# A change to a kernel

A Trainium2 kernel in Tile for eight cores. Each change is traced through the code before it is run; then its result is given, and at the end why.

## The inputs

From the reference program:

~~~python
kernel_name = 'mk_vit_tower_cls_d1_tok_img1024_r4_543267'
~~~

The reference program's inputs, by name, type and shape, before any split over the cores:

~~~text
x: bfloat16 [32, 3, 96, 96]
cls_tok: bfloat16 [1, 1, 256]
L0_tok_cls_token: bfloat16 [1, 1, 256]
L0_tok_cls_pos_embedding: bfloat16 [1, 1, 256]
L0_tok_ln1_g: bfloat16 [768]
L0_tok_ln1_b: bfloat16 [768]
L0_tok_W: bfloat16 [768, 256]
L0_tok_bias: bfloat16 [256]
L0_tok_ln2_g: bfloat16 [256]
L0_tok_ln2_b: bfloat16 [256]
L0_attn_W: bfloat16 [768, 256]
L0_attn_b: bfloat16 [768]
L0_ffn_centroids: bfloat16 [8, 256]
L0_ffn_ln_g: bfloat16 [8, 256]
L0_ffn_ln_b: bfloat16 [8, 256]
L0_ffn_w1: bfloat16 [8, 1024, 256]
L0_ffn_b1: bfloat16 [8, 1024]
L0_ffn_w2: bfloat16 [8, 256, 1024]
L0_ffn_b2: bfloat16 [8, 256]
~~~

## The kernel

This version passes the check below.

~~~python
import numpy as np
import ml_dtypes
from concourse import mybir
import concourse.bass as bass
BF = mybir.dt.bfloat16
F32 = mybir.dt.float32
FR = mybir.dt.float32r
F16 = mybir.dt.float16
OP = mybir.AluOpType
ACTF = mybir.ActivationFunctionType
AX = mybir.AxisListType
G8 = [list(range(8))]
CORES = ("core_a", "core_b", "hbm")
EPS = 1e-5
CAP = 48
NB = CAP // 16
T = 38
def input_shard_spec():
    return {
        "x": (CORES, None, None, None),
        "L0_ffn_ln_g": (CORES, None),
        "L0_ffn_ln_b": (CORES, None),
        "L0_ffn_w1": (CORES, None, None),
        "L0_ffn_b1": (CORES, None),
        "L0_ffn_w2": (CORES, None, None),
        "L0_ffn_b2": (CORES, None),
    }
def _consts():
    pos = np.arange(36)
    hy, wx = pos // 6, pos % 6
    omega = (1.0 / np.float32(10000.0) ** (np.arange(64, dtype=np.float32) / np.float32(63))).astype(np.float32)
    xx = wx[:, None].astype(np.float32) * omega[None]
    yy = hy[:, None].astype(np.float32) * omega[None]
    pe36 = np.concatenate([np.sin(xx), np.cos(xx), np.sin(yy), np.cos(yy)], 1)
    pe = np.zeros((128, 256), np.float32)
    t_of = np.arange(128) % 64
    i_of = np.arange(128) // 64
    valid = t_of < T
    for i in range(2):
        pe[64 * i + 2:64 * i + 38] = pe36
    nd = np.zeros((2, 128), np.float32)
    for b in range(2):
        nd[b] = valid & ((t_of >= 2) | ((b == 0) & (i_of == 0)))
    dup = lambda b, p: t_of[p] < 2 and not (b == 0 and i_of[p] == 0)
    L = np.zeros((3, 128, 128), np.float32)
    for li, (bs, bd) in enumerate(((0, 0), (0, 1), (1, 1))):
        for p in range(128):
            if not valid[p]:
                continue
            if dup(bd, p):
                if t_of[p] == 1 and bs == 0:
                    L[li, 0, p] = 1.0
                continue
            for q in range(128):
                if nd[bs, q] and (bs < bd or q < p):
                    L[li, q, p] = 1.0
    mask = np.zeros((128, T), np.float32)
    maskt = np.zeros((128, T), np.float32)
    delta = np.zeros((128, T), np.float32)
    s_of = np.arange(T)
    for p in range(128):
        t = t_of[p]
        if t < T:
            mask[p] = np.where(s_of > t, -1e30, 0.0)
            maskt[p] = np.where(t > s_of, -1e30, 0.0)
            delta[p, t] = 1.0
    bones = (i_of[:, None] == i_of[None, :]).astype(np.float32)
    ind = np.zeros((128, 384), np.float32)
    patch = (t_of >= 2) & valid
    ind[0, 0:128] = 1.0
    ind[1, 128:256] = patch
    ind[2, 256:384] = patch
    ind[3, 256:384] = t_of == 0
    ind[4, 256:384] = t_of == 1
    ind[5, 256:384] = t_of == 1
    pe_hi = pe.astype(ml_dtypes.bfloat16).astype(np.float32)
    pe_lo = pe - pe_hi
    row0 = np.zeros((128, 256), np.float32)
    row0[0, 0:128] = 1.0
    row0[0, 128:256] = ~valid
    e256 = np.tile(256.0 * np.arange(8), (128, 1))
    cb = np.concatenate([np.eye(128), ind, pe_hi, pe_lo, row0, mask, maskt, delta, bones, L[0], L[1], L[2], nd[0][:, None], nd[1][:, None], e256], 1)
    kmask = np.zeros((128, 4), np.float32)
    for p in range(128):
        kmask[p, (p % 64) // 16] = 1.0
    cf = np.concatenate([kmask, (nd.T - 1.0) * 1e4, np.tile(8.0 - np.arange(8), (128, 1)), np.eye(128)], 1)
    io = np.tile((256 * np.arange(8)[:, None] + np.arange(CAP)[None]).reshape(-1), (128, 1))
    return cb.astype(ml_dtypes.bfloat16), cf.astype(np.float32), io.astype(np.float16)
def kernel(tc, ins, outs):
    nc = tc.nc
    ET = mybir.EngineType
    with tc.sbuf_pool(name="sb", bufs=1) as pool, tc.psum_pool(name="ps", bufs=8) as pp:
        with tc.manual_schedule(engines={ET.PE, ET.DVE, ET.Activation}):
            _body(tc, nc, ins, outs, pool, pp)
def _body(tc, nc, ins, outs, pool, pp):
    ins = {k: v[(slice(None),) * len(v.shape)] for k, v in ins.items()}
    out = outs[0][:, :, :]
    cb_np, cf_np, io_np = _consts()
    cb_d = nc.inline_tensor(cb_np, name="cbf")
    cf_d = nc.inline_tensor(cf_np, name="cf32")
    io_d = nc.inline_tensor(io_np, name="cio")
    V, S, P, PE, Y = nc.vector, nc.scalar, nc.gpsimd, nc.tensor, nc.sync
    R2 = range(2)
    def sb(shape, dt, name):
        return pool.tile(shape, dt, name=name)
    def ps1(shape, dt, name):
        return pp.tile(shape, dt, name=name, tag="g")
    xt = sb([72, 16, 96], BF, "xt")
    xw = sb([72, 6, 16, 16], BF, "xw")
    idb = sb([128, 128], BF, "idb")
    W = sb([128, 2, 3, 256], BF, "W")
    NCB = cb_np.shape[1]
    cb = sb([128, NCB - 128], BF, "cb")
    cf = sb([128, cf_np.shape[1]], F32, "cf")
    io = sb([128, 8 * CAP], F16, "io")
    wq = sb([128, 6, 256], BF, "wq")
    w1 = sb([128, 8, 256], BF, "w1")
    w2 = sb([128, 2, 1024], BF, "w2")
    gb1 = sb([128, 2, 2, 3], BF, "gb1")
    vec = sb([6, 256], BF, "vec")
    rows = sb([128, 1024], BF, "rows")
    cen = sb([8, 256], BF, "cen")
    fgb = sb([128, 2, 2], BF, "fgb")
    fb1 = sb([128, 8], BF, "fb1")
    zb = sb([128, 128], BF, "zb")
    onesr = sb([128, 128], FR, "onesr")
    xT = sb([128, 6, 4, 64], FR, "xT")
    xsq = sb([128, 6, 4, 64], FR, "xsq")
    gW = sb([128, 6, 258], FR, "gW")
    V.memset(zb[:], 0.0)
    V.memset(rows[:], 0.0)
    S.dma_start(out=idb[:], in_=cb_d[:, 0:128])
    Y.dma_start(out=xt[:], in_=ins["x"].rearrange("b c (h p) w -> (b c h) p w", p=16))
    S.dma_start(out=gb1[:, 0], in_=ins["L0_tok_ln1_g"].rearrange("(a q c) -> q a c", a=2, c=3))
    Y.dma_start(out=W[:], in_=ins["L0_tok_W"].rearrange("(a q c) d -> q a c d", a=2, c=3))
    S.dma_start(out=gb1[:, 1], in_=ins["L0_tok_ln1_b"].rearrange("(a q c) -> q a c", a=2, c=3))
    S.preload_act_table_set("natural_log_exp_and_others")
    Y.dma_start(out=cb[:], in_=cb_d[:, 128:NCB])
    for j, (nm_, ap) in enumerate((("L0_tok_bias", None), ("L0_tok_ln2_g", None), ("L0_tok_ln2_b", None), ("cls_tok", 0), ("L0_tok_cls_token", 0), ("L0_tok_cls_pos_embedding", 0))):
        P.dma_start(out=vec[j:j + 1], in_=ins[nm_].unsqueeze(0) if ap is None else ins[nm_][0])
    Y.dma_start(out=wq[:], in_=ins["L0_attn_W"].rearrange("(n p) c -> p n c", p=128))
    Y.dma_start(out=rows[0:1, 0:768], in_=ins["L0_attn_b"].unsqueeze(0))
    Y.dma_start(out=cf[:], in_=cf_d[:, :])
    Y.dma_start(out=fgb[:, 0, :], in_=ins["L0_ffn_ln_g"][0].rearrange("(n p) -> p n", p=128))
    Y.dma_start(out=fgb[:, 1, :], in_=ins["L0_ffn_ln_b"][0].rearrange("(n p) -> p n", p=128))
    Y.dma_start(out=w1[:], in_=ins["L0_ffn_w1"][0].rearrange("(n p) d -> p n d", p=128))
    Y.dma_start(out=cen[:], in_=ins["L0_ffn_centroids"])
    Y.dma_start(out=w2[:], in_=ins["L0_ffn_w2"][0].rearrange("(n p) f -> p n f", p=128))
    Y.dma_start(out=io[:], in_=io_d[:, :])
    Y.dma_start(out=fb1[:], in_=ins["L0_ffn_b1"][0].rearrange("(n p) -> p n", p=128))
    Y.dma_start(out=rows[0:1, 768:1024], in_=ins["L0_ffn_b2"])
    o = 0
    def cut(n):
        nonlocal o
        o += n
        return cb[:, o - n:o]
    ind = cut(384)[0:6]
    peh, pel = cut(256), cut(256)
    e0 = cut(128)
    inv0 = cut(128)
    mask, maskt, delta = cut(T), cut(T), cut(T)
    bones = cut(128)
    Lm = [cut(128) for _ in range(3)]
    ndc = [cut(1), cut(1)]
    e256 = cut(8)
    kmask = cf[:, 0:4]
    ndb = cf[:, 4:6]
    e8 = cf[:, 6:14]
    idf = cf[:, 14:142]
    xTp = xT[:].rearrange("p c b t -> p (c b) t")
    xsp = xsq[:].rearrange("p c b t -> p (c b) t")
    V.memset(xTp[:, :, 0:2].bitcast(F32), 0.0)
    V.memset(xTp[:, :, 38:64].bitcast(F32), 0.0)
    V.memset(xsp[:, :, 0:2].bitcast(F32), 0.0)
    V.memset(onesr[:].bitcast(F32), 1.0)
    V.memset(gW[:, :, 256:258].bitcast(F32), 1.0)
    epst = sb([128, 2], F32, "epst")
    V.memset(epst[:, 0:1], EPS)
    V.memset(epst[:, 1:2], EPS * EPS)
    P.memset(xsp[:, :, 38:64].bitcast(F32), 0.0)
    Vt = [sb([128, 16, 17], BF, f"Vt{b}") for b in R2]
    pat = sb([128, 16, 17], BF, "pat")
    P.memset(pat[:], 0.0)
    P.memset(pat[0:1, :, 16:17], 1.0)
    for b in R2:
        P.memset(Vt[b][:, :, 16:17], 1.0)
    wi = [0]
    def warm(n):
        d = ps1([128, 128], F32, f"warm{wi[0]}")
        wi[0] += 1
        for _ in range(n):
            PE.matmul(d[:], lhsT=zb[:], rhs=zb[:], start=True, stop=True)
    warm(26)
    xps = [ps1([128, 3, 4, 36], F32, f"xps{a}") for a in range(2)]
    xtv = xt[:].rearrange("q p (w z) -> q w p z", w=6)
    V.tensor_copy(xw[:, 0:3], xtv[:, 0:3])
    V.tensor_copy(xw[:, 3:6], xtv[:, 3:6])
    g1f = sb([128, 6], F32, "g1f")
    S.copy(g1f[:], gb1[:, 0].rearrange("p a c -> p (a c)"))
    Wv = W[:].rearrange("p a c d -> p (a c) d")
    b1f = gb1[:, 1].rearrange("p a c -> p (a c)")
    for a in range(2):
        for w in range(6):
            PE.matmul(xps[a][:, :, :, w::6].rearrange("p c b h -> p b c h"), lhsT=xw[:, w, a * 8:a * 8 + 8].rearrange("q p z -> q (p z)"),
                      rhs=idb[0:72, 0:72], start=True, stop=True)
    def gwv(k):
        V.tensor_scalar(gW[:, k, 0:256], Wv[:, k], g1f[:, k:k + 1], None, OP.mult)
    def gws(k):
        S.activation(gW[:, k, 0:256], Wv[:, k], ACTF.Copy, scale=g1f[:, k:k + 1])
    def xte(k):
        V.tensor_copy(xT[:, 3 * k:3 * k + 3, :, 2:38], xps[k][:])
    def xse(k):
        S.activation(xsq[:, 3 * k:3 * k + 3, :, 2:38], xps[k][:], ACTF.Square)
    gwv(0), gwv(1), xte(0), gwv(2), xte(1)
    gws(3), gws(4), gws(5), xse(0), xse(1)
    ccp = ps1([128, 256], F32, "ccp")
    cbP = ccp[:]
    for k in range(6):
        PE.matmul(cbP, lhsT=b1f[:, k:k + 1].broadcast_to([128, 128]), rhs=Wv[:, k], start=(k == 0), stop=False)
    def rsq(dst, var, eps=None, scale=1.0, bias=0.0):
        S.activation(dst, var, ACTF.Ln, bias=epst[:, 0:1] if eps is None else eps, scale=scale)
        S.activation(dst, dst, ACTF.Exp, scale=-0.5, bias=bias)
    def each(shape, dt, name):
        return [sb(shape, dt, f"{name}{b}") for b in R2]
    F = [128, 256]
    C1 = [128, 1]
    nm, msq, var, r1, r2, ra = (each(C1, F32, n) for n in ("nm", "msq", "var", "r1", "r2", "ra"))
    u, z, wg, h, att, h1 = (each(F, F32, n) for n in ("u", "z", "wg", "h", "att", "hh"))
    st = [[sb([128, 6], F32, f"st{s}{b}") for b in R2] for s in range(3)]
    mv = [[sb([128, 2], F32, f"mv{s}{b}") for b in R2] for s in range(2)]
    xs0 = each(F, BF, "xs0")
    xsT = each([128, 2, 128], BF, "xsT")
    q = each([128, 2, 128], BF, "q")
    km = each([128, 4, 2, 128], BF, "km")
    yps, xp, qp, kp, vp = {}, {}, {}, {}, {}
    qps = ps1([128, 2, 2], F32, "qps")
    def xTb(t, k, b):
        return t[:, k, 2 * b:2 * b + 2].rearrange("p i t -> p (i t)")
    def pe_y(b):
        yps[b] = ps1([128, 258], F32, f"yps{b}")
        for k in range(6):
            PE.matmul(yps[b][:], lhsT=xTb(xT, k, b), rhs=gW[:, k], start=(k == 0), stop=(k == 5))
    def pe_q(b):
        for k in range(6):
            PE.matmul(qps[:, b], lhsT=xTb(xsq, k, b), rhs=onesr[:, 0:2], start=(k == 0), stop=(k == 5))
    csp = ps1([128, 256], F32, "csp")
    for k in range(6):
        PE.matmul(csp[:], lhsT=onesr[:], rhs=gW[:, k, 0:256], start=(k == 0), stop=(k == 5))
    csb = sb([128, 256], F32, "csb")
    S.copy(csb[:], csp[:])
    pe_y(0)
    pe_q(0)
    PE.matmul(cbP, lhsT=ind[:, 0:128], rhs=vec[:], start=False, stop=True)
    pe_y(1)
    pe_q(1)
    gbp = ps1([128, 2, 256], F32, "gbp")
    PE.matmul(gbp[:, 0], lhsT=ind[:, 128:256], rhs=vec[:], start=True, stop=True)
    PE.matmul(gbp[:, 1], lhsT=ind[:, 256:384], rhs=vec[:], start=True, stop=False)
    PE.matmul(gbp[:, 1], lhsT=idb[:], rhs=peh, start=False, stop=False)
    PE.matmul(gbp[:, 1], lhsT=idb[:], rhs=pel, start=False, stop=True)
    WT = sb([128, 2, 768], BF, "WT")
    wps = []
    for c in R2:
        wps.append(ps1([128, 768], BF, f"wps{c}"))
        for n in range(6):
            PE.transpose(wps[c][:, n * 128:(n + 1) * 128], wq[:, n, c * 128:(c + 1) * 128], idb[:])
    drep = sb([128, T, 8], BF, "drep")
    P.tensor_copy(drep[:], delta.unsqueeze(2).broadcast_to([128, T, 8]))
    fgf = sb([128, 2], F32, "fgf")
    P.tensor_copy(fgf[:], fgb[:, 0])
    fb1f = sb([128, 8], F32, "fb1f")
    w1u = sb([128, 2, 1024], BF, "w1u")
    w1T = sb([128, 2, 1024], BF, "w1T")
    w2T = sb([128, 8, 256], BF, "w2T")
    wp1, wp2 = {}, {}
    def pe_w1(c):
        wp1[c] = ps1([128, 1024], BF, f"w1p{c}")
        for n in range(8):
            PE.transpose(wp1[c][:, n * 128:(n + 1) * 128], w1[:, n, c * 128:(c + 1) * 128], idb[:])
    def pe_w2(hh):
        wp2[hh] = ps1([128, 4, 256], BF, f"w2p{hh}")
        for n in range(4):
            for c in range(2):
                PE.transpose(wp2[hh][:, n, c * 128:(c + 1) * 128], w2[:, c, (hh * 4 + n) * 128:(hh * 4 + n + 1) * 128], idb[:])
    def v_ln1(b):
        V.tensor_scalar(nm[b][:], yps[b][:, 256:257], -1.0 / 768, None, OP.mult)
        V.tensor_tensor(msq[b][:], nm[b][:], nm[b][:], OP.mult)
        V.scalar_tensor_tensor(var[b][:], qps[:, b, 0:1], 1.0 / 768, msq[b][:], OP.mult, OP.subtract)
        V.tensor_scalar(var[b][:], var[b][:], 0.0, None, OP.max)
    def v_u(b):
        V.scalar_tensor_tensor(u[b][:], csb[:], nm[b][:], yps[b][:, 0:256], OP.mult, OP.add)
    def v_z(b):
        V.scalar_tensor_tensor(z[b][:], u[b][:], r1[b][:], cbP, OP.mult, OP.add)
    def v_bn(s, b, t):
        V.bn_stats(st[s][b][:], t)
        V.bn_aggr(mv[s][b][:], st[s][b][:])
    def v_w(b):
        V.scalar_tensor_tensor(wg[b][:], z[b][:], mv[0][b][:, 0:1], gbp[:, 0], OP.subtract, OP.mult)
    def v_h(b):
        V.scalar_tensor_tensor(h[b][:], wg[b][:], r2[b][:], gbp[:, 1], OP.mult, OP.add)
    def v_xs0(b):
        V.tensor_scalar(xs0[b][:], h[b][:], mv[1][b][:, 0:1], ra[b][:], OP.subtract, OP.mult)
    v_ln1(0)
    v_u(0)
    rsq(r1[0][:], var[0][:])
    v_z(0)
    v_ln1(1)
    v_bn(0, 0, z[0][:])
    rsq(r1[1][:], var[1][:])
    v_u(1)
    rsq(r2[0][:], mv[0][0][:, 1:2])
    S.copy(WT[:, 0], wps[0][:])
    v_z(1)
    v_w(0)
    v_h(0)
    v_bn(0, 1, z[1][:])
    rsq(r2[1][:], mv[0][1][:, 1:2])
    v_bn(1, 0, h[0][:])
    rsq(ra[0][:], mv[1][0][:, 1:2])
    S.copy(WT[:, 1], wps[1][:])
    v_w(1)
    v_h(1)
    v_xs0(0)
    v_bn(1, 1, h[1][:])
    rsq(ra[1][:], mv[1][1][:, 1:2])
    v_xs0(1)
    def pe_xp(b):
        xp[b] = ps1([128, 2, 128], BF, f"xp{b}")
        for c in range(2):
            PE.transpose(xp[b][:, c], xs0[b][:, c * 128:(c + 1) * 128], idb[:])
        S.copy(xsT[b][:], xp[b][:])
    def pe_qkv(b):
        kp[b] = ps1([128, 2, 128], F32, f"kp{b}")
        qp[b] = ps1([128, 2, 128], F32, f"qp{b}")
        for n in (2, 3, 0, 1):
            dst = (qp if n < 2 else kp)[b][:, n % 2]
            PE.matmul(dst, lhsT=rows[:, n * 128:(n + 1) * 128], rhs=e0, start=True, stop=False)
            for c in range(2):
                PE.matmul(dst, lhsT=WT[:, c, n * 128:(n + 1) * 128], rhs=xsT[b][:, c], start=False, stop=(c == 1))
        vp[b] = ps1([128, 256], F32, f"vp{b}")
        PE.matmul(vp[b][:], lhsT=e0, rhs=rows[:, 512:768], start=True, stop=False)
        for c in range(2):
            PE.matmul(vp[b][:], lhsT=xsT[b][:, c], rhs=WT[:, c, 512:768], start=False, stop=(c == 1))
        S.activation(km[b][:, 0], kp[b][:], ACTF.Copy, scale=kmask[:, 0:1])
        V.tensor_scalar(km[b][:, 2], kp[b][:], kmask[:, 2:3], None, OP.mult)
        S.activation(km[b][:, 1], kp[b][:], ACTF.Copy, scale=kmask[:, 1:2])
        V.tensor_scalar(km[b][:, 3], kp[b][:], kmask[:, 3:4], None, OP.mult)
        S.copy(q[b][:], qp[b][:])
        S.copy(Vt[b][:, :, 0:16], vp[b][:].rearrange("p (h d) -> p h d", d=16))
    def sc_w1(c):
        P.tensor_scalar(w1T[:, c], w1u[:, c], fgf[:, c:c + 1], None, OP.mult)
    pe_w1(0)
    pe_xp(0)
    pe_qkv(0)
    pe_xp(1)
    pe_qkv(1)
    S.copy(w1u[:, 0], wp1[0][:])
    sc_w1(0)
    mrep = mask.unsqueeze(1).broadcast_to([128, 8, T])
    mtrep = maskt.unsqueeze(1).broadcast_to([128, 8, T])
    sps, stp, negm, Dm, PT = {}, {}, {}, {}, {}
    def pe_S(b, r):
        rs = slice(64 * r, 64 * r + 64)
        t = sps[b, r] = ps1([128, 304], F32, f"sps{b}{r}")
        PE.matmul(t[:], lhsT=idb[:], rhs=mrep, start=True, stop=False, skip_group_check=True)
        for hf in range(2):
            for i in range(2):
                os_ = slice(64 * i, 64 * i + 64)
                PE.matmul(t[os_, hf * 152:hf * 152 + 152], lhsT=q[b][rs, hf, os_], rhs=km[b][rs, :, hf, 64 * i:64 * i + T],
                          start=False, stop=(hf == 1), skip_group_check=True)
    def v_D(b, r):
        negm[b, r] = sb([128, 8], BF, f"negm{b}{r}")
        V.tensor_reduce(negm[b, r][:], sps[b, r][:].rearrange("p (a s) -> p a s", s=T), AX.X, OP.max, negate=True)
        Dm[b, r] = sb([128, T, 8], BF, f"D{b}{r}")
        V.tensor_tensor(Dm[b, r][:], drep[:], negm[b, r][:].unsqueeze(1).broadcast_to([128, T, 8]), OP.mult)
    def pe_ST(b, r):
        rs = slice(64 * r, 64 * r + 64)
        t = stp[b, r] = ps1([128, 304], F32, f"stp{b}{r}")
        PE.matmul(t[:], lhsT=idb[:], rhs=mtrep, start=True, stop=False, skip_group_check=True)
        for hf in range(2):
            for i in range(2):
                os_ = slice(64 * i, 64 * i + 64)
                for v in range(4):
                    PE.matmul(t[os_, hf * 152 + v * T:hf * 152 + (v + 1) * T], lhsT=km[b][rs, v, hf, os_], rhs=q[b][rs, hf, 64 * i:64 * i + T],
                              start=False, stop=False, skip_group_check=True)
    def pe_D(b, r):
        t = stp[b, r]
        PE.matmul(t[:], lhsT=bones, rhs=Dm[b, r][:].rearrange("p t a -> p a t"), start=False, stop=True, skip_group_check=True)
        PT[b, r] = sb([128, 8, T], BF, f"PT{b}{r}")
        S.activation(PT[b, r][:].rearrange("p a t -> p (a t)"), t[:], ACTF.Exp, scale=0.25)
    ops = {}
    def pe_AV(b):
        op = ops[b] = ps1([128, 272], F32, f"op{b}")
        PE.matmul(op[:], lhsT=inv0, rhs=pat[:].rearrange("p h d -> p (h d)"), start=True, stop=False, skip_group_check=True)
        for r in range(2):
            for i in range(2):
                ks = slice(64 * i, 64 * i + T)
                for rem in range(8):
                    hf, v = divmod(rem, 4)
                    hd = hf * 8 + r * 4 + v
                    PE.matmul(op[ks, hd * 17:hd * 17 + 17], lhsT=PT[b, r][ks, rem], rhs=Vt[b][ks, hd], start=False, stop=True, skip_group_check=True)
    rc = each([128, 16], F32, "rc")
    def v_att(b):
        oi = ops[b][:].rearrange("p (h d) -> p h d", d=17)
        V.reciprocal(rc[b][:], oi[:, :, 16])
        V.tensor_tensor(att[b][:].rearrange("p (h d) -> p h d", d=16), oi[:, :, 0:16], rc[b][:].unsqueeze(2).broadcast_to([128, 16, 16]), OP.mult)
        V.tensor_tensor(h1[b][:], h[b][:], att[b][:], OP.add)
    cenm = sb([8, 1], F32, "cenm")
    cenc = sb([8, 256], F32, "cenc")
    cT = sb([128, 2, 8], F32, "cT")
    def cent():
        V.tensor_reduce(cenm[:], cen[:], AX.X, OP.add)
        V.tensor_scalar(cenm[:], cenm[:], 1.0 / 256, None, OP.mult)
        V.tensor_scalar(cenc[:], cen[:], cenm[:], None, OP.subtract)
        cTp = ps1([128, 2, 8], F32, "cTp")
        for c in range(2):
            PE.transpose(cTp[:, c], cenc[:, c * 128:(c + 1) * 128], idf[0:8, 0:8])
        S.copy(cT[:], cTp[:])
    pe_S(0, 0)
    v_D(0, 0)
    pe_S(0, 1)
    pe_ST(0, 0)
    v_D(0, 1)
    pe_D(0, 0)
    pe_w1(1)
    S.copy(w1u[:, 1], wp1[1][:])
    sc_w1(1)
    pe_ST(0, 1)
    pe_S(1, 0)
    pe_D(0, 1)
    v_D(1, 0)
    pe_S(1, 1)
    pe_ST(1, 0)
    v_D(1, 1)
    pe_AV(0)
    pe_D(1, 0)
    pe_ST(1, 1)
    pe_D(1, 1)
    v_att(0)
    cent()
    pe_AV(1)
    mx = sb([128, 2], F32, "mx")
    lv = sb([128, 2, 2], F32, "lv")
    s2 = sb([128, 2], F32, "s2")
    slot = sb([128, 2], F32, "slot")
    hT = each([128, 2, 128], F32, "hT")
    ge = each([128, 8], F32, "ge")
    t1 = each([128, 8], F32, "tt")
    m2 = each(C1, F32, "mm")
    ns2 = each(C1, F32, "ns2")
    oh = each([128, 8], BF, "oh")
    Pm = each([128, 8 * CAP], BF, "Pm")
    xn = each(F, BF, "xn")
    base = each(F, F32, "base")
    hp, rawp, posp = {}, {}, {}
    def pe_hT(b):
        hp[b] = ps1([128, 2, 128], F32, f"hp{b}")
        for c in range(2):
            PE.transpose(hp[b][:, c], h1[b][:, c * 128:(c + 1) * 128], idf)
        S.copy(hT[b][:], hp[b][:])
    def pe_raw(b):
        rawp[b] = ps1([128, 8], F32, f"rawp{b}")
        for c in range(2):
            PE.matmul(rawp[b][:], lhsT=hT[b][:, c], rhs=cT[:, c], start=(c == 0), stop=(c == 1))
    def v_bn3(b):
        V.bn_stats(st[2][b][:], h1[b][:])
        V.bn_aggr(lv[:, b], st[2][b][:])
    def v_oh(b):
        V.tensor_reduce(mx[:, b:b + 1], rawp[b][:], AX.X, OP.max)
        V.scalar_tensor_tensor(ge[b][:], rawp[b][:], mx[:, b:b + 1], e8, OP.is_ge, OP.mult)
        V.tensor_reduce(m2[b][:], ge[b][:], AX.X, OP.max)
        V.tensor_scalar(oh[b][:], ge[b][:], m2[b][:], None, OP.is_equal)
    def pe_pos(b):
        posp[b] = ps1([128, 8], F32, f"posp{b}")
        PE.matmul(posp[b][:], lhsT=idb[:], rhs=e256, start=True, stop=False)
        if b == 1:
            PE.matmul(posp[b][:], lhsT=Lm[1], rhs=oh[0][:], start=False, stop=False)
        PE.matmul(posp[b][:], lhsT=Lm[2 * b], rhs=oh[b][:], start=False, stop=True)
    def v_slot(b):
        V.tensor_tensor_reduce(out=t1[b][:], in0=oh[b][:], in1=posp[b][:], scale=1.0, scalar=0.0, op0=OP.mult, op1=OP.add, accum_out=slot[:, b:b + 1])
        V.tensor_scalar(Pm[b][:], io[:], slot[:, b:b + 1], None, OP.is_equal)
    def s_rs2(b):
        rsq(s2[:, b:b + 1], lv[:, b, 1:2], eps=epst[:, 1:2], scale=1.0 + EPS, bias=ndb[:, b:b + 1])
    def v_ns2(b):
        V.scalar_tensor_tensor(ns2[b][:], lv[:, b, 0:1], -1.0, s2[:, b:b + 1], OP.mult, OP.mult)
    def s_xn(b):
        S.activation(xn[b][:], h1[b][:], ACTF.Identity, scale=s2[:, b:b + 1], bias=ns2[b][:])
    pe_hT(0)
    v_bn3(0)
    pe_raw(0)
    v_oh(0)
    s_rs2(0)
    v_att(1)
    pe_hT(1)
    v_ns2(0)
    v_bn3(1)
    pe_raw(1)
    pe_pos(0)
    s_xn(0)
    s_rs2(1)
    v_oh(1)
    v_ns2(1)
    pe_pos(1)
    s_xn(1)
    v_slot(0)
    v_slot(1)
    pe_w2(0)
    S.copy(w2T[:, 0:4], wp2[0][:])
    pe_w2(1)
    S.copy(w2T[:, 4:8], wp2[1][:])
    FW = 2 * CAP + 2
    send = sb([128, 8, FW], BF, "send")
    recv = sb([128, 8, FW], BF, "recv")
    ysend = sb([128, NB, 256], BF, "ysend")
    yr = sb([128, NB, 256], BF, "yr")
    fin = each([128, 8, 256], BF, "fin")
    mine = each(F, BF, "mine")
    with tc.collective(replica_groups=G8, shared_outs=[recv[:], yr[:], fin[0][:], fin[1][:]], sems=4) as cc:
        sems = cc.sems
        cntp = ps1([128, 8], F32, "cntp")
        PE.matmul(cntp[:], lhsT=ndc[0].broadcast_to([128, 128]), rhs=oh[0][:], start=True, stop=False)
        PE.matmul(cntp[:], lhsT=ndc[1].broadcast_to([128, 128]), rhs=oh[1][:], start=False, stop=True)
        cmx = sb([128, 1], F32, "cmx")
        V.tensor_reduce(cmx[:], cntp[:], AX.X, OP.max)
        V.tensor_copy(send[:, :, 2 * CAP:FW], cmx[:].unsqueeze(2).broadcast_to([128, 8, 2]))
        for c in range(2):
            dp = ps1([128, 8 * CAP], F32, f"dp{c}")
            for b in range(2):
                PE.matmul(dp[:], lhsT=xn[b][:, c * 128:(c + 1) * 128], rhs=Pm[b][:], start=(b == 0), stop=(b == 1))
            dst = send[:, :, c * CAP:(c + 1) * CAP]
            src = dp[:].rearrange("p (e j) -> p e j", j=CAP)
            if c == 0:
                V.tensor_copy(dst, src)
            else:
                S.copy(dst, src)
        n = cc.remote_dma_broadcast_einops(recv[:], send[:], remote_sem=sems[0], rearrange="R p S f -> S p R f")
        cc.wait_inc(sems[0], n, acquire=[recv[:]])
        b1p = ps1([128, 8], F32, "b1p")
        for f in range(8):
            for c in range(2):
                PE.matmul(b1p[:, f:f + 1], lhsT=w1u[:, c, f * 128:(f + 1) * 128], rhs=fgb[:, 1, c:c + 1], start=(c == 0), stop=(c == 1))
        V.tensor_tensor(fb1f[:], b1p[:], fb1[:], OP.add)
        r3 = sb([128, 2], F32, "r3")
        rsq(r3[:], lv[:, :, 1])
        alpha = sb([128, 2], F32, "alpha")
        V.tensor_tensor(alpha[:], mx[:], r3[:], OP.mult)
        V.tensor_scalar(alpha[:], alpha[:], -80.0, None, OP.max)
        S.activation(alpha[:], alpha[:], ACTF.Exp, scale=-1.0)
        nr3 = sb([128, 2], F32, "nr3")
        V.scalar_tensor_tensor(nr3[:], lv[:, :, 0], -1.0, r3[:], OP.mult, OP.mult)
        V.tensor_scalar(r3[:], r3[:], 1.0, None, OP.add)
        V.tensor_scalar(alpha[:], alpha[:], 1.0, None, OP.add)
        V.reciprocal(alpha[:], alpha[:])
        ptp = ps1([128, 2, NB, 128], BF, "ptp")
        for b in R2:
            for k in range(NB):
                PE.transpose(ptp[:, b, k], Pm[b][:].rearrange("p (q k) -> p k q", k=NB)[:, k], idb[:])
        PmT = sb([128, 2, NB, 128], BF, "PmT")
        V.tensor_copy(PmT[:], ptp[:])
        hid = sb([128, 8, 8, CAP], BF, "hid")
        yp = {}
        def pe_w1f(f):
            fp = ps1([128, 8 * CAP], F32, f"fp{f}")
            for c in range(2):
                PE.matmul(fp[:], lhsT=w1T[:, c, f * 128:(f + 1) * 128], rhs=recv[:, :, c * CAP:(c + 1) * CAP], start=(c == 0), stop=(c == 1))
            hv = hid[:, f].rearrange("p r j -> p (r j)")
            if f % 2 == 0:
                V.tensor_scalar(hv, fp[:], fb1f[:, f:f + 1], 0.0, OP.add, OP.max)
            else:
                S.activation(hv, fp[:], ACTF.Relu, bias=fb1f[:, f:f + 1])
        def pe_y2(k, f):
            if f == 0:
                yp[k] = ps1([128, 256], F32, f"yp{k}")
                PE.matmul(yp[k][:], lhsT=e0, rhs=rows[:, 768:1024], start=True, stop=False)
            PE.matmul(yp[k][:], lhsT=hid[:, f].rearrange("p r j -> p (r j)").rearrange("p (q k) -> p k q", k=NB)[:, k], rhs=w2T[:, f], start=False, stop=(f == 7))
        for f in range(8):
            pe_w1f(f)
            if f >= 3:
                pe_y2(0, f - 3)
        for b in R2:
            S.activation(base[b][:], h1[b][:], ACTF.Identity, scale=r3[:, b:b + 1], bias=nr3[:, b:b + 1])
        for f in range(6):
            pe_y2(1, f)
        for f in range(5, 8):
            pe_y2(0, f)
        V.tensor_copy(ysend[:, 0], yp[0][:])
        for f in range(6, 8):
            pe_y2(1, f)
        S.copy(ysend[:, 1], yp[1][:])
        for f in range(8):
            pe_y2(2, f)
        V.tensor_copy(ysend[:, 2], yp[2][:])
        n = cc.remote_dma_broadcast_einops(yr[:], ysend[:], remote_sem=sems[1], rearrange="R (S a) k d -> S (R a) k d")
        cc.wait_inc(sems[1], n, acquire=[yr[:]])
        ov_ = out.rearrange("(r b i) t d -> b i t r d", i=2, b=2)
        ns = []
        for b in R2:
            fo = ps1([128, 256], F32, f"fo{b}")
            for k in range(NB):
                PE.matmul(fo[:], lhsT=PmT[:, b, k], rhs=yr[:, k], start=(k == 0), stop=(k == NB - 1))
            V.scalar_tensor_tensor(mine[b][:], fo[:], alpha[:, b:b + 1], base[b][:], OP.mult, OP.add)
            ns.append(cc.remote_dma_broadcast_einops(fin[b][:], mine[b][:], remote_sem=sems[2 + b], repeat="R p f -> S p R f"))
        for b in R2:
            cc.wait_inc(sems[2 + b], ns[b], acquire=[fin[b][:]])
            for i in R2:
                Y.dma_start(out=ov_[b, i], in_=fin[b][64 * i:64 * i + T])
~~~

## The check

Each version is built for the chip and then run in the instruction-level simulator with its race detector on. The run must end, and the outputs must be finite and agree with the reference within bounds. A version can fail by a data race, a semaphore race, a deadlock, NaN or inf, wrong values, a read of memory that it has not written, or a refusal by the build. The simulator fills memory that was never written with NaN and refuses most reads of bytes that still belong to an earlier tile. Tile gives a tile its slot at its first write; tiles of one tag take their slots in the order in which the code first writes them, while other ready work may be reordered; a deadlock over slots is found when the kernel is built.

## Change 1, to the kernel above

~~~diff
--- before.py
+++ after.py
@@ -129,9 +129,9 @@
     gW = sb([128, 6, 258], FR, "gW")
     V.memset(zb[:], 0.0)
     V.memset(rows[:], 0.0)
-    S.dma_start(out=idb[:], in_=cb_d[:, 0:128])
     Y.dma_start(out=xt[:], in_=ins["x"].rearrange("b c (h p) w -> (b c h) p w", p=16))
     S.dma_start(out=gb1[:, 0], in_=ins["L0_tok_ln1_g"].rearrange("(a q c) -> q a c", a=2, c=3))
+    S.dma_start(out=idb[:], in_=cb_d[:, 0:128])
     Y.dma_start(out=W[:], in_=ins["L0_tok_W"].rearrange("(a q c) d -> q a c d", a=2, c=3))
     S.dma_start(out=gb1[:, 1], in_=ins["L0_tok_ln1_b"].rearrange("(a q c) -> q a c", a=2, c=3))
     S.preload_act_table_set("natural_log_exp_and_others")
@@ -185,11 +185,14 @@
     for b in R2:
         P.memset(Vt[b][:, :, 16:17], 1.0)
     wi = [0]
-    def warm(n):
-        d = ps1([128, 128], F32, f"warm{wi[0]}")
+    def warm(n, on=None):
+        src = zb[:] if on is None else on
+        d = ps1([128, src.shape[1]], F32, f"warm{wi[0]}")
         wi[0] += 1
         for _ in range(n):
-            PE.matmul(d[:], lhsT=zb[:], rhs=zb[:], start=True, stop=True)
+            PE.matmul(d[:], lhsT=zb[:], rhs=src, start=True, stop=True)
+    def bits(t):
+        return t[:].bitcast(BF).rearrange("p (n two) -> p n two", two=2)[:, :, 1]
     warm(26)
     xps = [ps1([128, 3, 4, 36], F32, f"xps{a}") for a in range(2)]
     xtv = xt[:].rearrange("q p (w z) -> q w p z", w=6)
@@ -203,6 +206,7 @@
         for w in range(6):
             PE.matmul(xps[a][:, :, :, w::6].rearrange("p c b h -> p b c h"), lhsT=xw[:, w, a * 8:a * 8 + 8].rearrange("q p z -> q (p z)"),
                       rhs=idb[0:72, 0:72], start=True, stop=True)
+        warm(4)
     def gwv(k):
         V.tensor_scalar(gW[:, k, 0:256], Wv[:, k], g1f[:, k:k + 1], None, OP.mult)
     def gws(k):
@@ -213,10 +217,6 @@
         S.activation(xsq[:, 3 * k:3 * k + 3, :, 2:38], xps[k][:], ACTF.Square)
     gwv(0), gwv(1), xte(0), gwv(2), xte(1)
     gws(3), gws(4), gws(5), xse(0), xse(1)
-    ccp = ps1([128, 256], F32, "ccp")
-    cbP = ccp[:]
-    for k in range(6):
-        PE.matmul(cbP, lhsT=b1f[:, k:k + 1].broadcast_to([128, 128]), rhs=Wv[:, k], start=(k == 0), stop=False)
     def rsq(dst, var, eps=None, scale=1.0, bias=0.0):
         S.activation(dst, var, ACTF.Ln, bias=epst[:, 0:1] if eps is None else eps, scale=scale)
         S.activation(dst, dst, ACTF.Exp, scale=-0.5, bias=bias)
@@ -225,6 +225,7 @@
     F = [128, 256]
     C1 = [128, 1]
     nm, msq, var, r1, r2, ra = (each(C1, F32, n) for n in ("nm", "msq", "var", "r1", "r2", "ra"))
+    epm = each(C1, F32, "epm")
     u, z, wg, h, att, h1 = (each(F, F32, n) for n in ("u", "z", "wg", "h", "att", "hh"))
     st = [[sb([128, 6], F32, f"st{s}{b}") for b in R2] for s in range(3)]
     mv = [[sb([128, 2], F32, f"mv{s}{b}") for b in R2] for s in range(2)]
@@ -233,7 +234,7 @@
     q = each([128, 2, 128], BF, "q")
     km = each([128, 4, 2, 128], BF, "km")
     yps, xp, qp, kp, vp = {}, {}, {}, {}, {}
-    qps = ps1([128, 2, 2], F32, "qps")
+    qps = {}
     def xTb(t, k, b):
         return t[:, k, 2 * b:2 * b + 2].rearrange("p i t -> p (i t)")
     def pe_y(b):
@@ -241,15 +242,19 @@
         for k in range(6):
             PE.matmul(yps[b][:], lhsT=xTb(xT, k, b), rhs=gW[:, k], start=(k == 0), stop=(k == 5))
     def pe_q(b):
+        qps[b] = ps1([128, 2], F32, f"qps{b}")
         for k in range(6):
-            PE.matmul(qps[:, b], lhsT=xTb(xsq, k, b), rhs=onesr[:, 0:2], start=(k == 0), stop=(k == 5))
+            PE.matmul(qps[b][:], lhsT=xTb(xsq, k, b), rhs=onesr[:, 0:2], start=(k == 0), stop=(k == 5))
+    pe_y(0)
+    pe_q(0)
     csp = ps1([128, 256], F32, "csp")
     for k in range(6):
         PE.matmul(csp[:], lhsT=onesr[:], rhs=gW[:, k, 0:256], start=(k == 0), stop=(k == 5))
     csb = sb([128, 256], F32, "csb")
-    S.copy(csb[:], csp[:])
-    pe_y(0)
-    pe_q(0)
+    ccp = ps1([128, 256], F32, "ccp")
+    cbP = ccp[:]
+    for k in range(6):
+        PE.matmul(cbP, lhsT=b1f[:, k:k + 1].broadcast_to([128, 128]), rhs=Wv[:, k], start=(k == 0), stop=False)
     PE.matmul(cbP, lhsT=ind[:, 0:128], rhs=vec[:], start=False, stop=True)
     pe_y(1)
     pe_q(1)
@@ -283,10 +288,12 @@
             for c in range(2):
                 PE.transpose(wp2[hh][:, n, c * 128:(c + 1) * 128], w2[:, c, (hh * 4 + n) * 128:(hh * 4 + n + 1) * 128], idb[:])
     def v_ln1(b):
+        S.activation(msq[b][:], yps[b][:, 256:257], ACTF.Square, scale=1.0 / 768)
         V.tensor_scalar(nm[b][:], yps[b][:, 256:257], -1.0 / 768, None, OP.mult)
-        V.tensor_tensor(msq[b][:], nm[b][:], nm[b][:], OP.mult)
-        V.scalar_tensor_tensor(var[b][:], qps[:, b, 0:1], 1.0 / 768, msq[b][:], OP.mult, OP.subtract)
-        V.tensor_scalar(var[b][:], var[b][:], 0.0, None, OP.max)
+        V.scalar_tensor_tensor(var[b][:], qps[b][:, 0:1], 1.0 / 768, msq[b][:], OP.mult, OP.max)
+        V.tensor_scalar(epm[b][:], msq[b][:], -1.0, EPS, OP.mult, OP.add)
+    def r_ln1(b):
+        rsq(r1[b][:], var[b][:], eps=epm[b][:])
     def v_u(b):
         V.scalar_tensor_tensor(u[b][:], csb[:], nm[b][:], yps[b][:, 0:256], OP.mult, OP.add)
     def v_z(b):
@@ -301,34 +308,48 @@
     def v_xs0(b):
         V.tensor_scalar(xs0[b][:], h[b][:], mv[1][b][:, 0:1], ra[b][:], OP.subtract, OP.mult)
     v_ln1(0)
+    r_ln1(0)
+    S.copy(csb[:], csp[:])
     v_u(0)
-    rsq(r1[0][:], var[0][:])
+    v_ln1(1)
     v_z(0)
-    v_ln1(1)
+    r_ln1(1)
+    warm(3, bits(u[0]))
     v_bn(0, 0, z[0][:])
-    rsq(r1[1][:], var[1][:])
     v_u(1)
+    warm(3, bits(z[0]))
     rsq(r2[0][:], mv[0][0][:, 1:2])
     S.copy(WT[:, 0], wps[0][:])
     v_z(1)
+    warm(3, bits(u[1]))
     v_w(0)
+    warm(3, bits(z[1]))
+    v_bn(0, 1, z[1][:])
     v_h(0)
-    v_bn(0, 1, z[1][:])
+    warm(3, bits(wg[0]))
     rsq(r2[1][:], mv[0][1][:, 1:2])
     v_bn(1, 0, h[0][:])
+    warm(3, bits(h[0]))
     rsq(ra[0][:], mv[1][0][:, 1:2])
     S.copy(WT[:, 1], wps[1][:])
     v_w(1)
     v_h(1)
     v_xs0(0)
+    warm(2, bits(wg[1]))
     v_bn(1, 1, h[1][:])
     rsq(ra[1][:], mv[1][1][:, 1:2])
     v_xs0(1)
+    cenm = sb([8, 1], F32, "cenm")
+    cenc = sb([8, 256], F32, "cenc")
+    cT = sb([128, 2, 8], F32, "cT")
+    V.tensor_reduce(cenm[:], cen[:], AX.X, OP.add)
+    V.tensor_scalar(cenm[:], cenm[:], 1.0 / 256, None, OP.mult)
+    V.tensor_scalar(cenc[:], cen[:], cenm[:], None, OP.subtract)
     def pe_xp(b):
         xp[b] = ps1([128, 2, 128], BF, f"xp{b}")
         for c in range(2):
             PE.transpose(xp[b][:, c], xs0[b][:, c * 128:(c + 1) * 128], idb[:])
-        S.copy(xsT[b][:], xp[b][:])
+        (S.copy if b == 0 else V.tensor_copy)(xsT[b][:], xp[b][:])
     def pe_qkv(b):
         kp[b] = ps1([128, 2, 128], F32, f"kp{b}")
         qp[b] = ps1([128, 2, 128], F32, f"qp{b}")
@@ -349,12 +370,15 @@
         S.copy(Vt[b][:, :, 0:16], vp[b][:].rearrange("p (h d) -> p h d", d=16))
     def sc_w1(c):
         P.tensor_scalar(w1T[:, c], w1u[:, c], fgf[:, c:c + 1], None, OP.mult)
+    def s_w1(c, hh):
+        S.copy(w1u[:, c, 512 * hh:512 * hh + 512], wp1[c][:, 512 * hh:512 * hh + 512])
+    pe_xp(0)
     pe_w1(0)
-    pe_xp(0)
     pe_qkv(0)
     pe_xp(1)
     pe_qkv(1)
-    S.copy(w1u[:, 0], wp1[0][:])
+    s_w1(0, 0)
+    s_w1(0, 1)
     sc_w1(0)
     mrep = mask.unsqueeze(1).broadcast_to([128, 8, T])
     mtrep = maskt.unsqueeze(1).broadcast_to([128, 8, T])
@@ -405,13 +429,7 @@
         V.reciprocal(rc[b][:], oi[:, :, 16])
         V.tensor_tensor(att[b][:].rearrange("p (h d) -> p h d", d=16), oi[:, :, 0:16], rc[b][:].unsqueeze(2).broadcast_to([128, 16, 16]), OP.mult)
         V.tensor_tensor(h1[b][:], h[b][:], att[b][:], OP.add)
-    cenm = sb([8, 1], F32, "cenm")
-    cenc = sb([8, 256], F32, "cenc")
-    cT = sb([128, 2, 8], F32, "cT")
     def cent():
-        V.tensor_reduce(cenm[:], cen[:], AX.X, OP.add)
-        V.tensor_scalar(cenm[:], cenm[:], 1.0 / 256, None, OP.mult)
-        V.tensor_scalar(cenc[:], cen[:], cenm[:], None, OP.subtract)
         cTp = ps1([128, 2, 8], F32, "cTp")
         for c in range(2):
             PE.transpose(cTp[:, c], cenc[:, c * 128:(c + 1) * 128], idf[0:8, 0:8])
@@ -423,11 +441,12 @@
     v_D(0, 1)
     pe_D(0, 0)
     pe_w1(1)
-    S.copy(w1u[:, 1], wp1[1][:])
+    s_w1(1, 0)
+    pe_ST(0, 1)
+    pe_D(0, 1)
+    s_w1(1, 1)
     sc_w1(1)
-    pe_ST(0, 1)
     pe_S(1, 0)
-    pe_D(0, 1)
     v_D(1, 0)
     pe_S(1, 1)
     pe_ST(1, 0)
@@ -436,9 +455,8 @@
     pe_D(1, 0)
     pe_ST(1, 1)
     pe_D(1, 1)
+    cent()
     v_att(0)
-    cent()
-    pe_AV(1)
     mx = sb([128, 2], F32, "mx")
     lv = sb([128, 2, 2], F32, "lv")
     s2 = sb([128, 2], F32, "s2")
@@ -485,29 +503,36 @@
         V.scalar_tensor_tensor(ns2[b][:], lv[:, b, 0:1], -1.0, s2[:, b:b + 1], OP.mult, OP.mult)
     def s_xn(b):
         S.activation(xn[b][:], h1[b][:], ACTF.Identity, scale=s2[:, b:b + 1], bias=ns2[b][:])
+    dp = {}
+    def pe_dp(b):
+        for c in range(2):
+            if b == 0:
+                dp[c] = ps1([128, 8 * CAP], F32, f"dp{c}")
+            PE.matmul(dp[c][:], lhsT=xn[b][:, c * 128:(c + 1) * 128], rhs=Pm[b][:], start=(b == 0), stop=(b == 1))
     pe_hT(0)
+    pe_AV(1)
+    pe_raw(0)
     v_bn3(0)
-    pe_raw(0)
+    s_rs2(0)
     v_oh(0)
-    s_rs2(0)
     v_att(1)
+    pe_pos(0)
+    warm(3, bits(att[1]))
     pe_hT(1)
     v_ns2(0)
+    s_xn(0)
+    warm(1, bits(h1[1]))
+    pe_raw(1)
+    v_slot(0)
     v_bn3(1)
-    pe_raw(1)
-    pe_pos(0)
-    s_xn(0)
     s_rs2(1)
+    pe_dp(0)
     v_oh(1)
     v_ns2(1)
     pe_pos(1)
     s_xn(1)
-    v_slot(0)
     v_slot(1)
-    pe_w2(0)
-    S.copy(w2T[:, 0:4], wp2[0][:])
-    pe_w2(1)
-    S.copy(w2T[:, 4:8], wp2[1][:])
+    pe_dp(1)
     FW = 2 * CAP + 2
     send = sb([128, 8, FW], BF, "send")
     recv = sb([128, 8, FW], BF, "recv")
@@ -524,17 +549,18 @@
         V.tensor_reduce(cmx[:], cntp[:], AX.X, OP.max)
         V.tensor_copy(send[:, :, 2 * CAP:FW], cmx[:].unsqueeze(2).broadcast_to([128, 8, 2]))
         for c in range(2):
-            dp = ps1([128, 8 * CAP], F32, f"dp{c}")
-            for b in range(2):
-                PE.matmul(dp[:], lhsT=xn[b][:, c * 128:(c + 1) * 128], rhs=Pm[b][:], start=(b == 0), stop=(b == 1))
             dst = send[:, :, c * CAP:(c + 1) * CAP]
-            src = dp[:].rearrange("p (e j) -> p e j", j=CAP)
+            src = dp[c][:].rearrange("p (e j) -> p e j", j=CAP)
             if c == 0:
                 V.tensor_copy(dst, src)
             else:
                 S.copy(dst, src)
         n = cc.remote_dma_broadcast_einops(recv[:], send[:], remote_sem=sems[0], rearrange="R p S f -> S p R f")
         cc.wait_inc(sems[0], n, acquire=[recv[:]])
+        pe_w2(0)
+        S.copy(w2T[:, 0:4], wp2[0][:])
+        pe_w2(1)
+        S.copy(w2T[:, 4:8], wp2[1][:])
         b1p = ps1([128, 8], F32, "b1p")
         for f in range(8):
             for c in range(2):
@@ -557,6 +583,7 @@
                 PE.transpose(ptp[:, b, k], Pm[b][:].rearrange("p (q k) -> p k q", k=NB)[:, k], idb[:])
         PmT = sb([128, 2, NB, 128], BF, "PmT")
         V.tensor_copy(PmT[:], ptp[:])
+        warm(8)
         hid = sb([128, 8, 8, CAP], BF, "hid")
         yp = {}
         def pe_w1f(f):
~~~

### Trace

1. Inventory, in diff order.
 - The `idb` DMA moves behind `gb1[:, 0]` on the ACT queue.
 - `warm` takes a moving operand. `bits` views an fp32 tile as strided bf16.
 - `warm(4)` follows each `xps` half.
 - The `ccp` matmuls move behind `csp`, and `yps0` and the `qps0` work move in front of it.
 - `qps` becomes two tiles. `epm` and `r_ln1` are new, and `v_ln1` is rewritten.
 - The `csb` copy moves later. Warms sit among the layer norms.
 - The centroid arithmetic moves up. `xsT[1]` is evacuated by VectorE. The `w1u` copy is split into halves.
 - `pe_AV(1)`, `pe_pos`, `v_slot` and `s_xn` are reordered.
 - `dp` is built outside the collective, and `pe_w2` moves inside it. `warm(8)` follows `PmT`.

2. DMA move: does anything read `idb` before it is written? The first reader is `rhs=idb[0:72, 0:72]`, later in the code, on a tile dependency. The first warm uses only `zb`. The new place changes timing only.

3. `bits` and `warm`. A [128,256] fp32 tile becomes [128,512] bf16, then [128,256,2], and index 1 gives [128,256] with step 2. `d` is [128,256] fp32, 1 KiB, in one bank. lhsT is `zb` [128,128] bf16, so K is 128 and M is 128, and both operands are bf16 in SBUF. The partition dimension stays dim 0. The result is never read. The start is 2 bytes past a 4-byte boundary, and the Trainium skill's SBUF page asks only for a multiple of the element size, which bf16 has there.

4. Are the warm sources written first? `u[0]`: `v_u(0)` precedes. `z[0]`: `v_z(0)` precedes `warm(3, bits(z[0]))`. `u[1]`, `z[1]`, `wg[0]`, `h[0]` and `wg[1]` each have their `v_` call above the warm. `att[1]` and `h1[1]` come from `v_att(1)`, two lines above the first of those warms. All 128 partitions and 256 columns are written in each. None is rewritten later, so no write waits behind a warm.

5. LN arithmetic. Column 256 of `yps` is the sum over 768 inputs, because `gW[:, :, 256:258]` is 1. `Square` with scale 1/768 gives mean². `var` is max(q/768, mean²). `epm` is `EPS` minus mean². `Ln(var + epm)` is then ln(E[x²] − mean² + EPS), with the clamp moved from 0 to mean².
 Padding rows: x and xsq are zero, so this is ln(1e-5), finite. For real rows the variance far exceeds rounding unless the mean dwarfs the spread, which image-like random data does not suggest. `epm[b][:]` is a [128,1] fp32 bias, written by VectorE before `r_ln1` reads it.
 `scalar_tensor_tensor` has one PSUM input (`qps[b]`), the other being SBUF `msq`.

6. Bank sharing: ScalarE reads `yps[b]` for `msq` while VectorE reads the same column for `nm`. Could that collide? Tile tracks pairs of engines on one bank and orders them. The old shared `qps` bank is split, so VectorE reading `qps0` no longer meets TensorE writing `qps1`.

7. Accumulation groups. `cbP`: six matmuls with start only at k=0, then the `ind` matmul with `stop=True`, all in one bank with no other group. `v_z` reads it afterwards. `dp[0]` and `dp[1]` each open at b=0 and close at b=1, in separate tiles. A `first_mm` elsewhere clears only its own bank, by the Trainium skill's PSUM page, so `pe_pos(1)` in between leaves their partial sums alone.

8. PSUM slots, first part. Number the tiles: warm0 1, xps0 2, warm1 3, xps1 4, warm2 5, yps0 6, qps0 7, csp 8, ccp 9, yps1 10, qps1 11, gbp 12, wps0 13, wps1 14. At 14, eight tiles (6 to 13) may be live. Does their release need a later TensorE instruction? `qps0` ends at `var[0]`, which needs `msq[0]` and tiles 6 and 7 only. Even if 14 must take the slot of 6, `v_u(0)` needs `csb`, whose copy follows `r_ln1(0)` on ScalarE and reads 8. All of that comes from matmuls before 14, so it proceeds.

9. Slots among warms 15 to 21, taking the strict reading where tile n waits for n−8. 17 (`u[1]`) waits for `ccp`, ended by `v_z(1)`. 20 (`h[0]`) waits for `gbp`, ended by `v_h(1)`. The VectorE and ScalarE chains between them read only tiles 6 to 14, and no warm output. ScalarE's order is msq0, r1(0), csb, msq1, r1(1), r2(0), WT0, r2(1), ra0, WT1, ra1; each input comes from VectorE work coded earlier. No cycle.

10. Slots, QKV: xp0 22, w1p0 23, kp0 24, qp0 25, vp0 26, xp1 27, kp1 28, qp1 29, vp1 30. `w1p0` is held until `s_w1(0, 1)`, behind the batch 1 copies. sps00 is 31, and may wait for 23; those ScalarE copies need only tiles up to 30. `xsT[1]` on VectorE stands behind `km[0]` entries 2 and 3, which need only kp0.

11. Slots, attention: sps01 32, stp00 33, w1p1 34, stp01 35, sps10 36, sps11 37, stp10 38, op0 39, stp11 40, cTp 41, hp0 42. `w1p1` is held past the PT(0,1) Exp. That Exp needs `pe_D(0, 1)`, which precedes 36, so 42 can take its slot. `sc_w1(1)` stands behind both halves of `w1u[:, 1]`, columns 0:512 and 512:1024, total 1024.

12. Routing section: op1 43, rawp0 44, posp0 45, warm 46, hp1 47, warm 48, rawp1 49, dp0 50, dp1 51, posp1 52, cntp 53. 51 may wait for op1, read by `v_att(1)`, which 46 already needed. 53 may wait for posp0, ended by `v_slot(0)`. VectorE there runs bn3(0), oh0, att1, ns2(0), slot0, bn3(1), oh1, ns2(1), slot1. `ns2(0)` needs `s_rs2(0)`, placed right behind the hT0 copy. `s_xn(0)` follows `v_ns2(0)`. `pe_dp(0)` needs `xn[0]` and `Pm[0]`, both coded earlier. `pe_raw(0)` needs `cT`, whose copy precedes the hT0 copy. Every edge points back.

13. Moved centroids: `cen` arrives on a sync-queue DMA that waits on no VectorE work coded after the reduce. `cent()` reads `cenc` later. Names `cenm`, `cenc` and `cT` are defined before use.

14. Collective: `dp[c]` is read after `pe_dp(1)`; the slices of `send` tile columns 0:48, 48:96 and 96:98, all written before the broadcast. `pe_w2` and the `w2T` copies now follow `wait_inc` but precede `pe_y2`, and touch no shared output. wp20 54, wp21 55, b1p 56, ptp 57, warm 58 waits at most for dp0, copied to `send` long before. Each `wp2` is 4·256·2 = 2048 bytes, one bank. Semaphores and their counts are unchanged.

15. Weighing: neither a slot cycle, nor an unwritten read, nor a broken group has been found. The riskiest new access is the warm read of fp32 tiles through `bits`, closed by `rearrange("p (n two) -> p n two", two=2)[:, :, 1]` over fully written tiles. What remains is builder treatment of that bitcast and the numeric change in `epm`. The forecast is a pass.

Verdict before the run: it passes the check (chance of passing: 87 in 100).

### Result

The version passed the check.

## Why change 1 passed

A near version produced NaN or inf:

~~~text
concourse.bass_interp.WorkerFailure: Worker process crashed during simulation: 1 (exit code 1), 2 (exit code 1), 3 (exit code 1), 4 (exit code 1), 5 (exit code 1), 6 (exit code 1), 7 (exit code 1), 8 (exit code 1)
Worker 1 raised bass_rust.NonfiniteError: u0_244 has 77 nan elements, 0.11749267578125%
(The other workers' errors are in this exception's `raised`, and on stderr.)
~~~

From that version to this one:

~~~diff
--- before.py
+++ after.py
@@ -193,5 +193,5 @@
             PE.matmul(d[:], lhsT=zb[:], rhs=src, start=True, stop=True)
     def bits(t):
-        return t[:].bitcast(BF)
+        return t[:].bitcast(BF).rearrange("p (n two) -> p n two", two=2)[:, :, 1]
     warm(26)
     xps = [ps1([128, 3, 4, 36], F32, f"xps{a}") for a in range(2)]
~~~

The place most likely to break is the new warm-up operand. `bits` views a finite fp32 tile as bf16. Each fp32 word gives two bf16 elements: the low one holds only mantissa bits, so any pattern can appear, all-ones exponent included. The high one holds the sign, the eight exponent bits and the top seven mantissa bits, and can be NaN or inf only if its fp32 word is. `[:, :, 1]` keeps only the high element.

The near version returned `t[:].bitcast(BF)` whole. Its message counts "77 nan elements, 0.11749267578125%" in `u0_244`. 77 of 65536 is exactly that share, and 65536 is 128·512, the bf16 view of `u[0]`; as fp32 it would have 128·256 = 32768 elements. The reader is therefore very likely the first warm on data, `warm(3, bits(u[0]))`. The message names the tensor, not the instruction.

Zero weights in `zb` and an unread `d` do not help, since the simulator refused NaN in the tensor itself. The rule comes from the message, and from the fp32 and bf16 layouts. Whether the chip would mind a NaN in a discarded product was not run.

The trace in hindsight. Steps 3 and 15 decided it. Step 15 named the right access, `bits`, and the right line, `[:, :, 1]`, but closed it by "over fully written tiles". Full writes do not keep low halves finite: the near version used the same written tiles and stopped. Why index 1 is the safe half was never asked; step 3 ended at alignment and "The result is never read".

One clause is false. Step 9 says of ScalarE's list that "each input comes from VectorE work coded earlier", but `msq0` and `msq1` read `yps`, and the `csb` and `WT` copies read `csp` and `wps`, all written by TensorE. Those matmuls and transposes are coded earlier too, so "No cycle" stands. The slot counts (14, 21, 42, 53, 58) recount correctly.

Step 5's view of the data's mean and spread is a guess. The pass settles, in the simulator, the doubts about the bitcast and `epm`.

To carry over. When a matmul is fed a tile bitcast to a narrower float, even for a discarded result, check which bits of each word become elements; for finite fp32 viewed as bf16, only the high half is sure to be finite.
